# A change to a kernel

A Trainium2 kernel in Tile for eight cores. Each change is traced through the code before it is run; then its result is given, and at the end why.

## The inputs

From the reference program:

~~~python
kernel_name = 'mk_conv_preact_d2_conv_nhwc384_r4_37ca4e'
~~~

The reference program's inputs, by name, type and shape, before any split over the cores:

~~~text
x: bfloat16 [32, 56, 56, 96]
L0_conv_qkv_w: bfloat16 [288, 96]
L0_conv_qkv_b: bfloat16 [288]
L0_conv_proj_w: bfloat16 [96, 96]
L0_conv_proj_b: bfloat16 [96]
L0_conv_rel_table: bfloat16 [169, 12]
~~~

## The kernel

This version passes the check below.

~~~python
import numpy as np
import ml_dtypes
from concourse import bass, mybir
from concourse.libnrt import PhysicalAddress
from concourse.replica_groups import (
    get_dma_mask_from_physical,
    logical_to_physical_core_id,
)
BF = mybir.dt.bfloat16
F32 = mybir.dt.float32
AF = mybir.ActivationFunctionType
AL = mybir.AluOpType
ET = mybir.EngineType
NIMG = 4
TOK = 3136
SCALE = 8.0 ** -0.5
TINY = 1e-30
def input_shard_spec():
    return {"x": (("core_a", "core_b", "hbm"), None, None, None)}
def _constants():
    bf = ml_dtypes.bfloat16
    ident = np.eye(128, dtype=np.float32)
    flip = np.zeros((49, 128), np.float32)
    for kf in range(49):
        flip[kf, 48 - kf] = 1.0
        flip[kf, 64 + 48 - kf] = 1.0
    band = np.zeros((96, 2, 96), np.float32)
    for n, cnt in enumerate((1, 5)):
        for c in range(96):
            band[max(0, c - 10): min(96, c + 10), n, c] = cnt
    grp = np.zeros((96, 96), np.float32)
    for c in range(96):
        for e in range(96):
            if c // 3 == e // 3:
                grp[c, e] = 1.0
    qmask = np.zeros((96, 4), np.float32)
    for c in range(96):
        qmask[c, (c // 8) % 4] = 1.0
    perm = np.zeros((96, 4, 96), np.float32)
    for w in range(2):
        for hp in range(2):
            for h2 in range(6):
                for d in range(8):
                    perm[(2 * h2 + hp) * 8 + d, w * 2 + hp, h2 * 16 + w * 8 + d] = 1.0
    low = np.arange(7) < 4
    rowid = np.repeat(low, 7)
    colid = np.tile(low, 7)
    maskm = np.zeros((128, 4, 2, 49), np.float32)
    for kind in range(4):
        for pr in range(2):
            for w in range(2):
                m = np.ones((49, 49), bool)
                if kind >= 2:
                    m &= rowid[:, None] == rowid[None, :]
                if kind % 2 == 1 and pr == 1 and w == 1:
                    m &= colid[:, None] == colid[None, :]
                maskm[w * 64: w * 64 + 49, kind, pr, :] = m
    big = np.zeros((128, 1224), np.float32)
    big[:, 0:128] = ident
    big[0:49, 128:256] = flip
    big[0:96, 256:448] = band.reshape(96, 192)
    big[0:96, 448:832] = perm.reshape(96, 384)
    big[:, 832:1224] = maskm.reshape(128, 392)
    sml = np.zeros((128, 388), np.float32)
    sml[0:96, 0:96] = grp
    sml[0:96, 96:100] = qmask
    for m in range(3):
        for p in range(128):
            sml[p, 100 + m * 96: 196 + m * 96] = grp[(m * 128 + p) % 96]
    return big.astype(bf), sml
def kernel(tc, ins, outs):
    nc = tc.nc
    x, out = ins["x"], outs[0]
    with (
        tc.sbuf_pool(name="const", bufs=1) as cp,
        tc.sbuf_pool(name="work", bufs=2) as wp,
        tc.psum_pool(name="ps", bufs=1) as pp,
        tc.tile_pool(name="dr", bufs=1, space=bass.MemoryType.DRAM) as dr,
    ):
        land = [dr.tile([7, 56, 56, 96], BF, name=f"land{i}") for i in range(NIMG)]
        with tc.collective(
            replica_groups=[list(range(8))],
            shared_outs=[t[:] for t in land],
            sems=NIMG,
        ) as cc:
            _body(tc, nc, ins, x, out, cp, wp, pp, land, cc)
def _body(tc, nc, ins, x, out, cp, wp, pp, land, cc):
    pe, act, dve, pool = nc.tensor, nc.scalar, nc.vector, nc.gpsimd
    def psm(shape, dt, name):
        return pp.tile(shape, dt, name=name, tag="m", bufs=3)
    act.preload_act_table_set("natural_log_exp_and_others")
    def load_image(i):
        xw = wp.tile([112, 2688], BF, name="xw")
        v = xw[:].rearrange("(r h) f -> r h f", h=2)
        for r0, n, src in ((0, 53, 3), (53, 3, 0)):
            rows = x[i, src: src + n]
            nc.sync.dma_start(out=v[r0: r0 + n, 0, :], in_=rows[:, 3:31, :].rearrange("r c k -> r (c k)"))
            nc.sync.dma_start(out=v[r0: r0 + n, 1, 0:2400], in_=rows[:, 31:56, :].rearrange("r c k -> r (c k)"))
            nc.sync.dma_start(out=v[r0: r0 + n, 1, 2400:2688], in_=rows[:, 0:3, :].rearrange("r c k -> r (c k)"))
        return xw
    xws = {0: load_image(0)}
    warm = cp.tile([128, 512], BF, name="warm")
    dve.memset(warm[:], 0.0)
    def heat(n, t=None):
        if t is None:
            t = psm([128, 512], F32, "pheat")
        f = t[:]
        nd = len(f.shape)
        if nd == 3:
            f = f.rearrange("p a b -> p (a b)")
        for _ in range(n):
            pe.matmul(f, warm[:, 0: f.shape[0]], warm[:, 0: f.shape[1]], start=True, stop=True)
    heat(24)
    big_a, sml_a = _constants()
    big = cp.tile([128, 1224], BF, name="big")
    nc.scalar.dma_start(out=big[:], in_=nc.inline_tensor(big_a, name="k_big")[:, :])
    wraw = cp.tile([96, 4, 96], BF, name="wraw")
    nc.scalar.dma_start(out=wraw[:, 0:3, :], in_=ins["L0_conv_qkv_w"].rearrange("(t o) i -> o t i", t=3))
    nc.scalar.dma_start(out=wraw[:, 3, :], in_=ins["L0_conv_proj_w"][:, :])
    sml = cp.tile([128, 388], F32, name="sml")
    nc.scalar.dma_start(out=sml[:], in_=nc.inline_tensor(sml_a, name="k_sml")[:, :])
    brow = cp.tile([4, 96], BF, name="brow")
    nc.scalar.dma_start(out=brow[0:3, :], in_=ins["L0_conv_qkv_b"].rearrange("(t o) -> t o", t=3))
    nc.scalar.dma_start(out=brow[3:4, :], in_=ins["L0_conv_proj_b"].rearrange("(u o) -> u o", u=1))
    biasf = cp.tile([49, 588], BF, name="biasf")
    tab = ins["L0_conv_rel_table"]
    tap = tab[:, :]
    for ky in range(7):
        src = bass.AP(tensor=tap.tensor, offset=tap.offset + ky * 156, ap=[[12, 7], [156, 7], [1, 84]])
        (nc.sync if ky % 2 else nc.scalar).dma_start(
            out=biasf[ky * 7: ky * 7 + 7, :].rearrange("p (y f) -> p y f", y=7), in_=src)
    ident, flip, perm = big[:, 0:128], big[0:49, 128:256], big[0:96, 448:832]
    band = big[0:96, 256:448].rearrange("p (n c) -> p n c", n=2)
    maskm = big[:, 832:1224].rearrange("p (k r q) -> p k r q", k=4, r=2)
    grp, qmask = sml[0:96, 0:96], sml[0:96, 96:100]
    grp3 = sml[:, 100:388].rearrange("p (m c) -> p m c", m=3)
    ones = cp.tile([112, 1], BF, name="ones")
    dve.memset(ones[:], 1.0)
    epsc = cp.tile([96, 1], F32, name="epsc")
    dve.memset(epsc[:], 1e-5)
    tinyc = cp.tile([128, 1], F32, name="tinyc")
    dve.memset(tinyc[:], TINY)
    braw = cp.tile([96, 4], F32, name="braw")
    brb = cp.tile([96, 4], BF, name="brb")
    pbr = psm([96, 4], BF, "pbr")
    pe.transpose(pbr[:], brow[:], ident[0:4, 0:4])
    dve.tensor_copy(brb[:], pbr[:])
    dve.tensor_copy(braw[:], pbr[:])
    wt = cp.tile([96, 4, 96], BF, name="wt")
    pw = psm([96, 4, 96], BF, "pw")
    for t in range(4):
        pe.transpose(pw[:, t, :], wraw[:, t, :], ident[0:96, 0:96])
    dve.tensor_copy(wt[:], pw[:])
    wpj = cp.tile([96, 4, 96], BF, name="wpj")
    pw2 = psm([96, 4, 96], F32, "pw2")
    for t in range(4):
        pe.matmul(pw2[:, t, :], perm[:, t * 96: t * 96 + 96], wt[:, 3, :], start=True, stop=True)
    dve.tensor_copy(wpj[:], pw2[:])
    qb = cp.tile([96, 1], F32, name="qb")
    dve.tensor_scalar(qb[:], braw[:, 0:1], SCALE, None, AL.mult)
    pb = cp.tile([96, 1], F32, name="pb")
    pw3 = psm([96, 1], F32, "pw3")
    pe.matmul(pw3[:], wt[:, 3, :], brb[:, 2:3], start=True, stop=True)
    dve.tensor_tensor(pb[:], pw3[:], braw[:, 3:4], AL.add)
    eb0 = cp.tile([128, 588], BF, name="eb0")
    for lo, hi in ((0, 300), (300, 588)):
        pb_ = psm([128, 300], F32, "pbias")
        pe.matmul(pb_[:, 0: hi - lo], flip, biasf[:, lo:hi], start=True, stop=True)
        act.activation(eb0[:, lo:hi], pb_[:, 0: hi - lo], AF.Exp)
    eb = cp.tile([128, 4, 3, 2, 4, 49], BF, name="eb")
    eb0v = eb0[:].rearrange("p (q g j) -> p g j q", g=3, j=4)
    for kind in range(4):
        for pr in range(2):
            for g in range(3):
                dve.tensor_tensor(
                    eb[:, kind, g, pr, :, :],
                    eb0v[:, g],
                    maskm[:, kind, pr, :].unsqueeze(1).to_broadcast([128, 4, 49]),
                    AL.mult,
                )
    kts = [cp.tile([96, 16, 64], BF, name=f"kt{n}") for n in range(2)]
    vbs = [cp.tile([128, 8, 12, 2, 9], BF, name=f"vb{n}") for n in range(2)]
    pbuf = [cp.tile([128, 1176 + 16], BF, name=f"pb{n}") for n in range(3)]
    xn2s = [cp.tile([96, 32 * 112 + 16], BF, name=f"xn2_{n}") for n in range(1)]
    xsqs = [cp.tile([96, 32 * 112 + 16], BF, name=f"xsq_{n}") for n in range(1)]
    ssqs = [cp.tile([96, TOK + 16], BF, name=f"ssq_{n}") for n in range(1)]
    x1s = [cp.tile([96, TOK + 16], BF, name=f"x1_{n}") for n in range(2)]
    for t in kts:
        pool.memset(t[:], 0.0)
    for t in vbs:
        pool.memset(t[:], 0.0)
        pool.memset(t[0:64, :, :, 0, 8:9], 1.0)
        pool.memset(t[64:128, :, :, 1, 8:9], 1.0)
    for t in pbuf:
        pool.memset(t[:, 1176:], 1.0)
    for t in xn2s + xsqs:
        pool.memset(t[:, 32 * 112:], 0.0)
        v = t[:, 0: 32 * 112].rearrange("p (c h r) -> p c h r", h=2, r=56)
        pool.memset(v[:, 0:2, 0, :], 0.0)
        pool.memset(v[:, 30:32, 1, :], 0.0)
    a2 = cp.tile([96, 31 * 112], F32, name="a2")
    a4 = cp.tile([96, 29 * 112], F32, name="a4")
    b5 = cp.tile([96, TOK + 16], BF, name="b5")
    p2 = cp.tile([96, 31 * 112], BF, name="p2")
    for t in ssqs + x1s + [b5]:
        pool.memset(t[:, TOK:], 0.0)
    def rstd_of(mv, name):
        st = wp.tile([96, 4], F32, name=name)
        dve.tensor_copy(st[:, 0:2], mv)
        dve.tensor_tensor(st[:, 2:3], st[:, 0:1], st[:, 0:1], AL.mult)
        dve.tensor_tensor(st[:, 2:3], st[:, 1:2], st[:, 2:3], AL.subtract)
        dve.tensor_scalar(st[:, 2:3], st[:, 2:3], 0.0, None, AL.max)
        act.activation(st[:, 2:3], st[:, 2:3], AF.Ln, bias=epsc[:])
        act.activation(st[:, 2:3], st[:, 2:3], AF.Exp, scale=-0.5)
        dve.scalar_tensor_tensor(st[:, 3:4], st[:, 0:1], -1.0, st[:, 2:3], AL.mult, AL.mult)
        return st
    xts, xns, qms, st8 = {}, {}, {}, {}
    def prep(i):
        xw = xws.pop(i)
        if i + 1 < NIMG:
            xws[i + 1] = load_image(i + 1)
        x2 = wp.tile([112, 2688], BF, name="x2", bufs=1)
        if i == 0:
            dve.tensor_tensor(x2[:], xw[:], xw[:], AL.mult)
        xt = wp.tile([96, TOK], BF, name="xt")
        for e in range(4):
            pt = psm([96, 7, 112], BF, "pt")
            for f in range(7):
                j = 7 * e + f
                pe.transpose(pt[:, f, :], xw[:, j * 96: j * 96 + 96], ident[0:112, 0:112])
            src = pt[:].rearrange("p f (a b h) -> p h a b f", a=8, b=7)
            dst = xt[:].rearrange("p (a e b f) -> p e a b f", a=8, e=8, b=7)
            dve.tensor_copy(dst[:, e], src[:, 0])
            act.copy(dst[:, 4 + e], src[:, 1])
            if i > 0:
                f = slice(e * 672, e * 672 + 672)
                pool.tensor_tensor(x2[:, f], xw[:, f], xw[:, f], AL.mult)
            yield
        ps = psm([128, 2, 3], F32, "pstat")
        for k, t in ((0, xw), (1, x2)):
            for m in range(3):
                for j in range(7):
                    a = (j * 3 + m) * 128
                    pe.matmul(ps[:, k, m: m + 1], t[:, a: a + 128], ones[:], start=j == 0, stop=j == 6)
        s1 = wp.tile([128, 2, 3], F32, name="s1")
        dve.tensor_scalar(s1[:], ps[:], 1.0 / 9408.0, None, AL.mult)
        yield
        pg = psm([96, 2], F32, "pg")
        for m in range(3):
            pe.matmul(pg[:], grp3[:, m, :], s1[:, :, m], start=m == 0, stop=m == 2)
        st = rstd_of(pg[:], "st1")
        yield
        xn = wp.tile([96, TOK + 16], BF, name="xn")
        pool.memset(xn[:, TOK:], 0.0)
        dve.tensor_scalar(xn[:, 0:TOK], xt[:], st[:, 2:3], st[:, 3:4], AL.mult, AL.add)
        xts[i], xns[i] = xt, xn
        yield
    def qkv(i, ch):
        xn = xns[i]
        hq = 3 if i * 4 + ch < 5 else 1
        t0 = ch * 784
        qt = wp.tile([96, 784], BF, name="qt")
        qm = wp.tile([96, 4, 784], BF, name="qm")
        kt = kts[ch % 2]
        vb = vbs[ch % 2]
        vc = wp.tile([128, 8, 96], BF, name="vc")
        qms[i, ch] = qm
        for n in range(2):
            pq = psm([96, 392], F32, "pq")
            heat(hq, pq)
            pe.matmul(pq[:], wt[:, 0, :], xn[:, t0 + n * 392: t0 + n * 392 + 392], start=True, stop=True)
            dve.tensor_scalar(qt[:, n * 392: n * 392 + 392], pq[:], SCALE, qb[:], AL.mult, AL.add)
            yield
            pv = psm([128, 4, 96], F32, "pv")
            heat(hq, pv)
            for pr in range(4):
                for w in range(2):
                    a = t0 + ((n * 4 + pr) * 2 + w) * 49
                    pe.matmul(pv[w * 64: w * 64 + 64, pr, :], xn[:, a: a + 64], wt[:, 2, :], start=True, stop=True)
            act.copy(vc[:, n * 4: n * 4 + 4, :], pv[:])
            yield
            pk = psm([96, 392], F32, "pk")
            heat(hq, pk)
            pe.matmul(pk[:], wt[:, 1, :], xn[:, t0 + n * 392: t0 + n * 392 + 392], start=True, stop=True)
            act.copy(kt[:, n * 8: n * 8 + 8, 0:49], pk[:].rearrange("p (w q) -> p w q", w=8))
            yield
        vcv = vc[:].rearrange("p r (h d) -> p r h d", d=8)
        pool.tensor_copy(vb[0:49, :, :, 0, 0:8], vcv[0:49])
        pool.tensor_copy(vb[64:113, :, :, 1, 0:8], vcv[64:113])
        for j in range(4):
            dve.tensor_scalar(qm[:, j, :], qt[:], qmask[:, j: j + 1], None, AL.mult)
            if j == 1:
                yield
        yield
    live = {}
    def scores(s):
        i, ch, half, grpn = s // 16, s // 4 % 4, s // 2 % 2, s % 2
        kt, qm = kts[ch % 2], qms[i, ch]
        pt_ = pbuf[s % len(pbuf)]
        pt4 = pt_[:, 0:1176].rearrange("p (g r j q) -> p g r j q", g=3, r=2, j=4)
        sg = [pp.tile([128, 2, 4, 49], F32, name="sg", bufs=3) for _ in range(3)]
        for pr in range(2):
            for g in range(3):
                for w in range(2):
                    win = half * 8 + (grpn * 2 + pr) * 2 + w
                    pe.matmul(
                        sg[g][w * 64: w * 64 + 64, pr, :, :],
                        kt[32 * g: 32 * g + 32, win, :],
                        qm[32 * g: 32 * g + 32, :, win * 49: win * 49 + 49],
                        start=True, stop=True,
                    )
        for g in range(3):
            act.activation(pt4[:, g], sg[g][:], AF.Exp)
        kind = (2 if ch == 3 and half == 1 else 0) + grpn
        ebk = eb[:, kind].rearrange("p g r j q -> p (g r j q)")
        dve.tensor_tensor(pt_[:, 0:1176], pt_[:, 0:1176], ebk, AL.mult)
    def values(s):
        ch, half, grpn = s // 4 % 4, s // 2 % 2, s % 2
        vb, pt_ = vbs[ch % 2], pbuf[s % len(pbuf)]
        if grpn == 0:
            live["po"] = pp.tile([128, 4, 6, 2, 9], F32, name="po", bufs=2)
        po = live["po"]
        for pr in range(2):
            for h in range(12):
                g, j = divmod(h, 4)
                hp, h2 = h % 2, h // 2
                o = g * 392 + pr * 196 + j * 49
                pe.matmul(
                    po[hp * 64: hp * 64 + 64, grpn * 2 + pr, h2, :, :],
                    pt_[:, o: o + 64],
                    vb[:, half * 4 + grpn * 2 + pr, h, :, :],
                    start=True, stop=True,
                )
        if grpn == 1:
            rz = wp.tile([128, 4, 6, 2], F32, name="rz")
            dve.reciprocal(rz[:], po[:, :, :, :, 8])
            on = wp.tile([128, 4, 96], BF, name="on")
            dve.tensor_tensor(
                on[:].rearrange("p r (h w d) -> p (r h w) d", h=6, w=2),
                po[:].rearrange("p r h w d -> p (r h w) d")[:, :, 0:8],
                rz[:].rearrange("p r h w -> p (r h w)").unsqueeze(2).to_broadcast([128, 48, 8]),
                AL.mult,
            )
            live["on"] = on
    def turn(s):
        on = live["on"]
        ptr = psm([96, 4, 2, 64], BF, "ptr")
        for pr in range(4):
            pe.transpose(ptr[:, pr, :, :], on[:, pr, :], ident)
        ot = wp.tile([96, 2, 4, 49], BF, name="ot")
        act.copy(ot[:].rearrange("p h r q -> p r h q"), ptr[:, :, :, 0:49])
        live["ot"] = ot
    def project(s):
        i, arow = s // 16, s % 16 // 2
        xt, ot = xts[i], live["ot"]
        x1 = x1s[i % 2]
        if arow == 0:
            st8[i] = wp.tile([96, 8, 6], F32, name="bns")
        px = psm([96, 56, 7], F32, "px")
        pxv = px[:].rearrange("p (r w f) b -> p w r b f", r=4, w=2)
        xtv = xt[:].rearrange("p (a r w q) -> p a w r q", a=8, r=4, w=2)
        for w in range(2):
            for hp in range(2):
                pe.matmul(pxv[:, w], wpj[:, w * 2 + hp, :], ot[:, hp], start=hp == 0, stop=False)
            pe.matmul(pxv[:, w], ident[0:96, 0:96], xtv[:, arow, w], start=False, stop=True)
        x1v = x1[:, 0:TOK].rearrange("p (j h r) -> p j h r", h=2, r=56)
        rr = slice(arow * 7, arow * 7 + 7)
        act.activation(x1v[:, :, 1, rr], px[:, 25:53, :], AF.Identity, bias=pb[:])
        dve.tensor_scalar(x1v[:, 3:28, 0, rr], px[:, 0:25, :], pb[:], None, AL.add)
        dve.tensor_scalar(x1v[:, 0:3, 0, rr], px[:, 53:56, :], pb[:], None, AL.add)
        dve.bn_stats(st8[i][:, arow, :], px[:].rearrange("p c b -> p (c b)"))
    obs = {}
    def local(i):
        x1, stats = x1s[i % 2], st8[i]
        last = i == NIMG - 1
        mv = wp.tile([96, 4], F32, name="mv")
        dve.bn_aggr(mv[:, 0:2], stats[:])
        dve.tensor_tensor(mv[:, 0:1], mv[:, 0:1], pb[:], AL.add)
        dve.tensor_tensor(mv[:, 2:3], mv[:, 0:1], mv[:, 0:1], AL.mult)
        dve.tensor_tensor(mv[:, 1:2], mv[:, 1:2], mv[:, 2:3], AL.add)
        dve.tensor_scalar(mv[:, 2:4], mv[:, 0:2], 1.0 / 3.0, None, AL.mult)
        pg = psm([96, 2], F32, "pg")
        pe.matmul(pg[:], grp, mv[:, 2:4], start=True, stop=True)
        st = rstd_of(pg[:], "st2")
        yield
        xn2, xsq, ssq = xn2s[0], xsqs[0], ssqs[0]
        dve.tensor_scalar(xn2[:, 2 * 112: 30 * 112], x1[:, 0:TOK], st[:, 2:3], st[:, 3:4], AL.mult, AL.add)
        v = xn2[:, 0: 32 * 112].rearrange("p (c h r) -> p c h r", h=2, r=56)
        dve.tensor_copy(v[:, 30:32, 0, :], v[:, 2:4, 1, :])
        dve.tensor_copy(v[:, 0:2, 1, :], v[:, 28:30, 0, :])
        if last:
            dve.tensor_tensor(xsq[:, 0: 32 * 112], xn2[:, 0: 32 * 112], xn2[:, 0: 32 * 112], AL.mult)
            staps = [(xn2, k) for k in range(5)]
            dtaps = [(xsq, k) for k in range(5)]
        else:
            dve.tensor_tensor(p2[:], xn2[:, 0: 31 * 112], xn2[:, 112: 32 * 112], AL.add)
            staps = [(p2, 0), (p2, 2), (xn2, 4)]
            dtaps = [(b5, 0)]
        yield
        ob = wp.tile([128, 28, 96], BF, name="ob")
        obs[i] = ob
        def cols(t, lo, n):
            return t[:, lo * 112: (lo + n) * 112]
        def boxes(p):
            if not last:
                lo, n = (0, 8) if p == 0 else (4 * p + 4, 4)
                pool.tensor_tensor(cols(xsq, lo, n), cols(xn2, lo, n), cols(xn2, lo, n), AL.mult)
                lo, n = (0, 6) if p == 0 else (4 * p + 2, 4)
                pool.tensor_tensor(cols(a2, lo, n), cols(xsq, lo, n), cols(xsq, lo + 1, n), AL.add)
                lo, n = 4 * p, 4
                pool.tensor_tensor(cols(a4, lo, n), cols(a2, lo, n), cols(a2, lo + 2, n), AL.add)
                pool.tensor_tensor(cols(b5, lo, n), cols(a4, lo, n), cols(xsq, lo + 4, n), AL.add)
        def sums(p):
            ps = psm([96, 448], F32, "ps")
            for z, (t, k) in enumerate(staps):
                a = p * 448 + k * 112
                pe.matmul(ps[:], ident[0:96, 0:96], t[:, a: a + 448], start=z == 0, stop=z == len(staps) - 1)
            act.activation(ssq[:, p * 448: p * 448 + 448], ps[:], AF.Square)
            for col, cnt in ((0, 3), (1, 4), (54, 4), (55, 3)):
                o = (col % 28) * 112 + (col // 28) * 56
                if o // 448 == p:
                    dve.tensor_scalar(ssq[:, o: o + 56], ssq[:, o: o + 56], 5.0 / cnt, None, AL.mult)
        def ratio(q):
            pd = psm([128, 4, 96], F32, "pd")
            pn = psm([128, 4, 96], F32, "pn")
            pxx = psm([128, 4, 96], F32, "pxx")
            for jj in range(4):
                a = (q * 4 + jj) * 112
                for z, (t, k) in enumerate(dtaps):
                    o = a + k * 112
                    pe.matmul(pd[:, jj, :], t[:, o: o + 128], band[:, 1, :], start=z == 0, stop=z == len(dtaps) - 1)
            for jj in range(4):
                a = (q * 4 + jj) * 112
                pe.matmul(pn[:, jj, :], ssq[:, a: a + 128], band[:, 0, :], start=True, stop=True)
            for jj in range(4):
                a = (q * 4 + jj) * 112
                pe.matmul(pxx[:, jj, :], x1[:, a: a + 128], ident[0:96, 0:96], start=True, stop=True)
            ln = wp.tile([128, 384], F32, name="ln")
            act.activation(ln[:], pd[:].rearrange("p j c -> p (j c)"), AF.Ln, bias=tinyc[:])
            act.activation(ln[:], ln[:], AF.Exp, scale=-1.0)
            rt = wp.tile([128, 384], BF, name="rt")
            dve.scalar_tensor_tensor(rt[:], pn[:].rearrange("p j c -> p (j c)"), TINY, ln[:], AL.add, AL.mult)
            dve.tensor_tensor(
                ob[:, q * 4: q * 4 + 4, :].rearrange("p j c -> p (j c)"),
                pxx[:].rearrange("p j c -> p (j c)"), rt[:], AL.add,
            )
        for p in range(8):
            if p < 7:
                boxes(p)
                sums(p)
                yield
            if p > 0:
                ratio(p - 1)
                yield
    def send(i):
        ob = obs.pop(i)
        parts = []
        for hf in range(2):
            for r0, n, dst in ((0, 53, 3), (53, 3, 0)):
                p0 = hf * 56 + r0
                parts.append((ob[p0: p0 + n, :, :].rearrange("p j c -> p (j c)"), dst, n, hf))
        for arm in tc.SwitchCoreId([ET.Pool, ET.SP]):
            rank = arm.logical % 8
            base = arm.logical - rank
            me = arm.pa.phys
            if rank == 0:
                inc = 0
                for r in range(1, 8):
                    other = logical_to_physical_core_id(base + r, arm.node_id_4)
                    inc += 4 * bin(get_dma_mask_from_physical(other, me)).count("1")
                cc.wait_entry_barrier(synchronizes=[land[i][:]])
                cc.wait_inc(cc.sems[i], inc, acquire=[land[i][:]])
                for src, dst, n, hf in parts:
                    nc.sync.dma_start(
                        out=out[i, dst: dst + n, hf * 28: hf * 28 + 28, :].rearrange("r c k -> r (c k)"), in_=src)
                ov = out.rearrange("(r i) h w c -> r i (h w c)", i=NIMG)
                nc.sync.dma_start(
                    out=ov[1:8, i, :].rearrange("r (p f) -> p r f", p=128),
                    in_=land[i][:].rearrange("r h w c -> r (h w c)").rearrange("r (p f) -> p r f", p=128),
                )
            else:
                dstc = logical_to_physical_core_id(base, arm.node_id_4)
                pa = PhysicalAddress.from_phys(dstc, node_id=arm.node_id_4)
                for src, dst, n, hf in parts:
                    cc.remote_dma(
                        land[i][rank - 1, dst: dst + n, hf * 28: hf * 28 + 28, :].rearrange("r c k -> r (c k)"),
                        src,
                        remote_sem=cc.sems[i],
                        pid=pa.pnc,
                        routing_id=pa.rid,
                        dma_engine_mask=get_dma_mask_from_physical(me, dstc),
                    )
    def run(gen, n=1 << 30):
        for _ in range(n):
            if next(gen, StopIteration) is StopIteration:
                return
    run(prep(0))
    run(qkv(0, 0))
    nslot = 16 * NIMG
    pend = loc = None
    with tc.manual_schedule(engines={ET.PE, ET.Activation, ET.DVE, ET.Pool}):
        for s in range(nslot + 4):
            i, t = s // 16, s % 16
            if s < nslot:
                scores(s)
            if 1 <= s <= nslot:
                values(s - 1)
            if s >= 2 and s % 2 == 0 and s - 2 < nslot:
                turn(s - 2)
            if s >= 3 and s % 2 == 1 and s - 3 < nslot:
                project(s - 3)
            if s >= nslot:
                continue
            if t == 0:
                pend = prep(i + 1) if i + 1 < NIMG else iter(())
            if t % 4 == 0 and t < 12:
                nq = s // 4 + 1
                nxt = qkv(nq // 4, nq % 4)
            if t == 12:
                run(pend)
                nxt = qkv(i + 1, 0) if i + 1 < NIMG else iter(())
            run(nxt, 2)
            if t >= 2:
                run(pend, 1)
            if t == 3 and i >= 1:
                loc = local(i - 1)
            if loc is not None and t >= 3:
                run(loc, 2 if t >= 9 else 1)
            if t == 15 and i >= 1:
                run(loc)
            if t == 1 and i >= 2:
                send(i - 2)
        loc = local(NIMG - 1)
        run(loc, 2)
        send(NIMG - 2)
        run(loc)
    send(NIMG - 1)
~~~

## The check

Each version is built for the chip and then run in the instruction-level simulator with its race detector on. The run must end, and the outputs must be finite and agree with the reference within bounds. A version can fail by a data race, a semaphore race, a deadlock, NaN or inf, wrong values, a read of memory that it has not written, or a refusal by the build. The simulator fills memory that was never written with NaN and refuses most reads of bytes that still belong to an earlier tile. Tile gives a tile its slot at its first write; tiles of one tag take their slots in the order in which the code first writes them, while other ready work may be reordered; a deadlock over slots is found when the kernel is built.

## Change 1, to the kernel above

~~~diff
--- before.py
+++ after.py
@@ -180,7 +180,7 @@
                 )
     kts = [cp.tile([96, 16, 64], BF, name=f"kt{n}") for n in range(2)]
     vbs = [cp.tile([128, 8, 12, 2, 9], BF, name=f"vb{n}") for n in range(2)]
-    pbuf = [cp.tile([128, 1176 + 16], BF, name=f"pb{n}") for n in range(3)]
+    pbuf = [cp.tile([128, 1176 + 16], BF, name=f"pb{n}") for n in range(4)]
     xn2s = [cp.tile([96, 32 * 112 + 16], BF, name=f"xn2_{n}") for n in range(1)]
     xsqs = [cp.tile([96, 32 * 112 + 16], BF, name=f"xsq_{n}") for n in range(1)]
     ssqs = [cp.tile([96, TOK + 16], BF, name=f"ssq_{n}") for n in range(1)]
@@ -257,7 +257,7 @@
         yield
     def qkv(i, ch):
         xn = xns[i]
-        hq = 3 if i * 4 + ch < 5 else 1
+        hq = 1 if i * 4 + ch < 5 else 0
         t0 = ch * 784
         qt = wp.tile([96, 784], BF, name="qt")
         qm = wp.tile([96, 4, 784], BF, name="qm")
@@ -311,6 +311,9 @@
                     )
         for g in range(3):
             act.activation(pt4[:, g], sg[g][:], AF.Exp)
+    def weigh(s):
+        ch, half, grpn = s // 4 % 4, s // 2 % 2, s % 2
+        pt_ = pbuf[s % len(pbuf)]
         kind = (2 if ch == 3 and half == 1 else 0) + grpn
         ebk = eb[:, kind].rearrange("p g r j q -> p (g r j q)")
         dve.tensor_tensor(pt_[:, 0:1176], pt_[:, 0:1176], ebk, AL.mult)
@@ -499,16 +502,18 @@
     nslot = 16 * NIMG
     pend = loc = None
     with tc.manual_schedule(engines={ET.PE, ET.Activation, ET.DVE, ET.Pool}):
-        for s in range(nslot + 4):
+        for s in range(nslot + 6):
             i, t = s // 16, s % 16
+            if 1 <= s <= nslot:
+                weigh(s - 1)
             if s < nslot:
                 scores(s)
-            if 1 <= s <= nslot:
-                values(s - 1)
-            if s >= 2 and s % 2 == 0 and s - 2 < nslot:
-                turn(s - 2)
-            if s >= 3 and s % 2 == 1 and s - 3 < nslot:
-                project(s - 3)
+            if 2 <= s <= nslot + 1:
+                values(s - 2)
+            if s >= 4 and s % 2 == 0 and s - 4 < nslot:
+                turn(s - 4)
+            if s >= 5 and s % 2 == 1 and s - 5 < nslot:
+                project(s - 5)
             if s >= nslot:
                 continue
             if t == 0:
@@ -522,14 +527,14 @@
             run(nxt, 2)
             if t >= 2:
                 run(pend, 1)
-            if t == 3 and i >= 1:
+            if t == 6 and i >= 1:
                 loc = local(i - 1)
-            if loc is not None and t >= 3:
-                run(loc, 2 if t >= 9 else 1)
-            if t == 15 and i >= 1:
+            if loc is not None:
+                run(loc, 2 if 6 <= t < 9 else 1)
+            if t == 4 and i >= 2:
                 run(loc)
-            if t == 1 and i >= 2:
                 send(i - 2)
+        run(loc)
         loc = local(NIMG - 1)
         run(loc, 2)
         send(NIMG - 2)
~~~

### Trace

1. The diff in order.
 - `pbuf` grows from 3 to 4 tiles of 2384 bytes per partition.
 - `hq` becomes 1 or 0, so there are fewer filler matmuls into `pq`, `pv`, `pk` (PSUM tag "m").
 - The multiply by `ebk` moves from `scores` into `weigh(s)`, on `pbuf[s % 4]`.
 - The loop runs `nslot + 6` trips: `weigh(s-1)`, `scores(s)`, `values(s-2)`, `turn(s-4)`, `project(s-5)`.
 - `local(i-1)` starts at t == 6 and carries into the next image. The forced `run(loc)` moves to t == 4 beside `send(i-2)`, and one more `run(loc)` follows the loop.

2. Space. One more `pbuf` tile adds 2384 bytes per partition, a small growth. The memset `pool.memset(t[:, 1176:], 1.0)` loops over all of `pbuf`, so the fourth pad is written. The largest read in `values` starts at 784 + 196 + 147 = 1127 and ends at 1191, inside 1192.

3. `heat(0, pq)` is an empty loop. Does anything depend on it? The real matmuls on `pq`, `pv` and `pk` each use `start=True`, so they overwrite. Partitions 49 to 63 of `pv` are also written, because `xn[:, a: a + 64]` has 64 columns. Nothing is lost.

4. `weigh`. Slot 10: `weigh(9)` on pbuf[1], `scores(10)` writes pbuf[2], `values(8)` reads pbuf[0]. Slot 0: no weigh and no values. Slot 64: `weigh(63)`, `values(62)`; slot 65: `values(63)`. Each value read follows its own weigh. The VectorE operands are SBUF bf16 as before, which is legal.

5. `live` and the tail. For an even e, `values(e+1)` in slot e+3 sets `live["on"]`, `turn(e)` in slot e+4 reads it, and `project(e)` in slot e+5 reads `live["ot"]`. The next `on` arrives in slot e+5 and the next `ot` in slot e+6. The last project, e = 62, falls in slot 67, below 70. The pairing holds.

6. `kts` and `vbs` alternate by chunk. `vb` for chunk c+1 is written in qkv step 7, slot 4c+3; the last reader of chunk c-1 is `values(4c-1)` in slot 4c+1. `kt` for c+1 is first written in slot 4c+1, after `scores(4c-1)`. Both hold.

7. `x1s` and `send`. For image 2, `local(0)` must end before `project(32)` in slot 37 overwrites `x1s[0]`. Steps of `local`: 1 statistics, 2 `xn2`, 3 sums(0), 4 sums(1), 5 ratio(0), and on to 14 sums(6), 15 ratio(5), 16 ratio(6), 17 end. Steps run: t = 6, 7, 8 take 6, t = 9 to 15 take 7, making 13; then t = 0 of the next image takes step 14, t = 1 step 15, t = 2 step 16, t = 3 ends it. It is done by slot 36, and `send(0)` follows. In the epilogue, `run(loc)` ends `local(2)` before `local(3)` uses `xn2s[0]`. This ordering is sound.

8. `xt` has two slots (`wp` bufs=2). Who still reads the older one when `prep(i+1)` writes a new one? `run(pend, 1)` still begins at t == 2, and its first step issues `dve.tensor_copy(dst[:, e], src[:, 0])`, the first write of the new `xt`. Its slot is that of `xts[i-1]`, whose last reader is `project(16i-2)`. That project used to be in slot 16i+1 (t = 1); now it is in slot 16i+3 (t = 3). So VectorE in t = 2 must wait for TensorE work emitted in t = 3. ScalarE's `act.copy(dst[:, 4 + e], ...)` on the same new tile waits as well.

9. Is that a cycle for image 1, slot 18? `loc` is None there. Tag "m" in order: `ptr`, `pv`, `pk`, then prep's `pt`, then `px` in slot 19. `pt` takes the slot `ptr` frees. `pv` and `pk` are read by ScalarE copies emitted before the stalled copy, so `px` can take `pv`'s slot. `scores(19)` needs the three `sg` tiles, freed by the exponentials of slot 18, which precede the stall. `values(17)` needs `weigh(17)`, emitted at the head of slot 18. `ot` comes from `turn` earlier in slot 18. TensorE therefore reaches `project(14)`, xt0 is freed, and VectorE continues. This trip is late but not stuck.

10. Image 2, slot 34 (t = 2). `prep(3)` writes `pt`, and its copies wait for the slot of xt1, held until `project(30)` in slot 35. Slot xt2 is no alternative: image 2 itself reads it still later. After `run(pend, 1)` the loop executes `if loc is not None: run(loc, ...)`, and by step 7 this is step 16, `ratio(6)`. It takes `pd`, `pn` and `pxx`, all tag "m", `bufs=3`.

11. Count those slots. `pt` occupies one until its readers run. `pd` and `pn` can take the slots freed by `pv` and `pk`. `pxx` needs a third:
 - `pt` is freed only by the stalled VectorE and ScalarE copies;
 - `pd` is read by `act.activation(ln[:], pd...)`, emitted on ScalarE behind the stalled `act.copy`;
 - `pn` is read by the VectorE `scalar_tensor_tensor` behind the stalled `tensor_copy`.
 
 So `pxx`'s matmuls cannot start.

12. Can `project(30)` overtake? TensorE is listed in `tc.manual_schedule(engines={ET.PE, ...})`, so its order is the written one, with `pxx` first. Independently, `px` shares tag "m" and is first written after `pxx`, so it cannot claim a slot earlier. The ring closes: copies of `pt` wait for xt1; xt1 waits for `project(30)`; that waits behind `pxx`; `pxx` waits for `pt`, `pd` or `pn`. The Trainium skill describes ScalarE and VectorE queues as strict FIFO and MATMULs as starting and completing in program order, so the chip offers no escape either.

13. Weighing. The remaining places hold: `weigh`, `pbuf`, `vbs`, `x1s` and the tail. The one fault is the slot cycle in slot 34, between the two `xt` slots and the three "m" slots. It follows from the written order on every schedule and would be found while the kernel is built. So no data fault comes earlier. The forecast is a deadlock.

Verdict before the run: it deadlocks (chance of passing: 6 in 100).

### Result

The version deadlocked.

~~~text
concourse.bass_interp.DeadlockException: Deadlock detected!
Tile xt_3071 (needed by I-3080, InstTensorCopy from kernel.py::233) is waiting for a slot of tag 'xt' (without tag= or offset=, a tile's tag is its name) of pool 'work' (bufs=2); all of that tag's slots are held by xt_1714, xt_557.
Tile pxx_3085 (needed by I-3094, InstMatmult from kernel.py::440) is waiting for a slot of tag 'm' of pool 'ps' (bufs=3); all of that tag's slots are held by pd_3083, pn_3084, pt_3072.
If the tiles on a line above must be live at the same time, raise bufs= for their tag or give some of them another tag.
Core 0, ins I-3081, InstTensorCopy from kernel.py::234 deadlocked waiting for instruction I-3080, InstTensorCopy from kernel.py::233 to complete in instruction I-3081
Core 0, ins I-3095, InstMatmult from kernel.py::440 deadlocked waiting for instruction I-3094, InstMatmult from kernel.py::440 to start in instruction I-3095
Core 0, ins I-3096, InstMatmult from kernel.py::440 deadlocked waiting for instruction I-3095, InstMatmult from kernel.py::440 to start in instruction I-3096
Core 0, ins I-3099, InstActivation from kernel.py::442 deadlocked waiting for instruction I-3081, InstTensorCopy from kernel.py::234 to start in instruction I-3099
Core 0, ins I-3100, InstActivation from kernel.py::443 deadlocked waiting for instruction I-3099, InstActivation from kernel.py::442 to complete in instruction I-3100
Core 0, ins I-3102, InstTensorScalarPtr from kernel.py::445 deadlocked waiting for instruction I-3100, I
~~~

## Trying a fix

Steps 8 to 12 found this: I-3080 is prep(3)'s first VectorE copy, held because xt_557 and xt_1714 fill tag 'xt'; I-3094 writes pxx_3085 of ratio(6), behind pd_3083, pn_3084 and pt_3072. Starting prep at t == 3 puts project(16i-2) first. The message is cut.

~~~diff
--- before.py
+++ after.py
@@ -526,5 +526,5 @@
                 nxt = qkv(i + 1, 0) if i + 1 < NIMG else iter(())
             run(nxt, 2)
-            if t >= 2:
+            if t >= 3:
                 run(pend, 1)
             if t == 6 and i >= 1:
~~~

In slot 16i+3 project(16i-2) is emitted before run(pend, 1), so the older xt loses its last reader before the new copies. The seven steps of prep then run in t = 3 to 9, still before the forced run(pend) at t == 12, and no memory is added. The risk is that send(0) in slot 36 now falls after two steps of prep(3), or a fault hidden by the deadlock; both look small. Chance of passing: 91 in 100.

The patched version passed the check.

The run confirms that starting `prep` at `t >= 3` removes the cycle, and no second fault showed up behind it; the patched version was not run on a chip. For the check, the patch cures the fault. For each next image `prep` starts one trip later, and so does its `load_image` call where it makes one. A third slot for `xt`, at 6272 more bytes per partition, is another place to mend, untested.

## Why change 1 failed

The deciding rule is that tiles of a tag are first written in code order, as the section on the check says, and that a tile waits while all slots of its tag are held, as the message shows; a slot frees only when all accesses to its tile, here ending with its readers, finish. In the kernel before the change, `project(16i-2)` came at t = 1, before `prep` at t = 2. The change moved it to t = 3, and in slot 34 `ratio(6)` is written between the two; as the engines keep the written order, a late `xt` slot becomes a ring there.

On a chip. The build stops while the instructions are being ordered, so no program exists and nothing reaches a chip.

The trace in hindsight. The forecast was right. Steps 8, 10 and 11 decided it, and they hold. The result also agrees with step 9, that slot 18 is late but not stuck: the message names `pxx`, which cannot occur there, since `loc` is still None. The checks in steps 4 to 7 on `weigh`, `vbs`, `x1s` and the tail were not reached by this run; the patched version keeps those lines and passed.

To carry over. When a pipeline is deepened, recompute for each rotating tag whether the last reader of the old tile is still written before the first write of the new one. If it is not, count the slots of every tag that the work written in between takes, in PSUM or SBUF, and see whether their readers stand behind the waiting instruction in an engine's order.
